# Decoder layer: causal attention, graph attention, and a gated mixture-of-experts feed-forward

A Trainium2 kernel in raw Bass, and a series of changes to it. Each change is traced through the code, then its result is given.

The kernel gives each engine its own program and orders the engines by counting semaphores alone. A loop over 76 slots carries 64 graph-attention units, one per slot, with the attention of later batches, the router and the first feed-forward steps spread over fixed slots by tables such as `SCORES_AT` and `GATE_EXP_AT` and by `FFN_AT`. The feed-forward part is a list `FFN` of 56 steps over weight loads: SP loads each weight set into one of three `wraw` slots and each step's gates into one of four `cb` slots, and Pool splits the weights into high and low parts. PE multiplies, Scalar applies `Silu` and rounds, and Vector runs `hidden(n)` to form the gated hidden values that `down(n)` accumulates in PSUM banks 0 to 3. The remaining steps and the two output normalisations follow the slot loop.

## The inputs

The reference program's inputs, by name, type and shape:

~~~text
x: float32 [4, 256, 256]
ctx_512: float32 [4, 256, 64]
L0_attn_w_qkv: float32 [768, 256]
L0_attn_b_qkv: float32 [768]
L0_attn_w_out: float32 [256, 256]
L0_attn_b_out: float32 [256]
L0_xattn_W0: float32 [8, 64, 32]
L0_xattn_a_self0: float32 [8, 32]
L0_xattn_a_neigh0: float32 [8, 32]
L0_xattn_b0: float32 [8, 32]
L0_xattn_W1: float32 [8, 256, 32]
L0_xattn_a_self1: float32 [8, 32]
L0_xattn_a_neigh1: float32 [8, 32]
L0_xattn_b1: float32 [8, 32]
L0_ffn_gate_w: float32 [16, 256]
L0_ffn_expert_gate_w: float32 [16, 176, 256]
L0_ffn_expert_up_w: float32 [16, 176, 256]
L0_ffn_expert_down_w: float32 [16, 256, 176]
L0_ffn_shared_gate_w: float32 [704, 256]
L0_ffn_shared_up_w: float32 [704, 256]
L0_ffn_shared_down_w: float32 [256, 704]
L0_ffn_shared_expert_gate_w: float32 [1, 256]
~~~

## The kernel

This version passes the check below. Parts that the changes do not touch are left out, as marked.

~~~python
import concourse.bass as bass
from concourse import mybir
from contextlib import ExitStack
B, T, D = 4, 256, 256
P = 128
NT = T // P
KD = D // P
NH, DH = 16, 16
SLOT = 64
VS = 32
CF, GH, GO = 64, 8, 32
PTS, ALS, ATS = 8, 5, 8
NE, FE, FS, TOPK = 16, 176, 704, 4
NG = NE + 1
NGP = NG + 1
NF = -(-(NE * FE + FS) // P)
NTT = B * NT
CHUNK = 512
NCH = B * T // CHUNK
EPS = 1e-5
NEG = -1e30
MASK_SCALE = 1e10
CAUSAL = P + T
SMX = 3 * DH + 2
BLOCKS = ((0, 0), (1, 0), (0, 1), (1, 1), (2, 0), (3, 0), (2, 1), (3, 1))
UNITS = 8 * len(BLOCKS)
SLOTS = UNITS + 12
PROJECT_AT = {5: (2, 0), 6: (2, 1), 7: (2, 2), 15: (3, 0), 16: (3, 1), 17: (3, 2)}
ROTATE_AT = {7: (2, 0), 8: (2, 1), 18: (3, 0), 19: (3, 1)}
TURN_AT = {9: 2, 26: 3}
SCORES_AT = {0: (1, 2, 5), 1: (1, 5, 8), 10: (2, 0, 1), 11: (2, 1, 2), 12: (2, 2, 3), 13: (2, 3, 4), 14: (2, 4, 6),
             15: (2, 6, 8), 27: (3, 0, 2), 28: (3, 2, 3), 29: (3, 3, 4), 30: (3, 4, 6), 31: (3, 6, 8)}
MAXIMA_AT = {2: 1, 16: 2, 32: 3}
EXPS_AT = {3: (1, 0, 2), 4: (1, 2, 4), 5: (1, 4, 6), 6: (1, 6, 8), 17: (2, 0, 1), 18: (2, 1, 2), 19: (2, 2, 3),
           20: (2, 3, 4), 21: (2, 4, 6), 22: (2, 6, 8), 33: (3, 0, 2), 34: (3, 2, 3), 35: (3, 3, 4), 36: (3, 4, 6),
           37: (3, 6, 8)}
VALUES_AT = {4: (1, 0, 1), 5: (1, 1, 2), 6: (1, 2, 3), 7: (1, 3, 4), 19: (2, 0, 1), 21: (2, 1, 2), 22: (2, 2, 3),
             23: (2, 3, 4), 34: (3, 0, 1), 36: (3, 1, 2), 37: (3, 2, 3), 38: (3, 3, 4)}
SUMS_AT = {5: (1, 0), 7: (1, 1), 21: (2, 0), 23: (2, 1), 36: (3, 0), 38: (3, 1)}
HEADS_AT = {7: 1, 24: 2, 38: 3}
OUT_AT = {7: 1, 25: 2, 39: 3}
NORM_AT = {7: 1, 26: 2, 39: 3}
XB_AT = {3: 1, 20: 2, 34: 3}
PREPARE_AT = {24: 4, 32: 5}
SPLIT_AT = {49: 0, 53: 1, 57: 2}
TURN_LOGITS_AT = {40: 0, 71: 1}
CENTER_AT = {41: 0, 71: 1}
GATE_EXP_AT = {41: 0, 72: 1}
BEST_AT = {45: 0, 72: 1}
GATES_AT = {46: 0, 73: 1}
TURN_GATES_AT = {48: 0, 74: 1}
def score_bank(i, u):
    if i == 0:
        return u % 2 * 4
    return 6 if i == 1 and u in (0, 2, 4) else 0
def turn_bank(i, n):
    return (0, 1, 4, 5)[n % 4] if i == 0 else n % 2 + (6 if i == 1 else 0)
def project_bank(i, piece):
    return piece if i == 0 else (6, 7, 6)[piece] if i == 1 else 3
AHEAD = 14
FFN_AT = UNITS - 1
LOADS = [(j, (0,)) for j in range(AHEAD)]
for j in range(AHEAD, NF):
    LOADS += [(j, (0, 1))] + ([(j - AHEAD, (1,))] if j < NF - 2 else [])
LOADS += [(AHEAD - 2, (1,)), (AHEAD - 1, (1,))]
FFN = [(w, j, c) for w, (j, cs) in enumerate(LOADS) for c in cs]
LAST = {w: n for n, (w, j, c) in enumerate(FFN)}
WSL, GSL = 3, 4
OUT_STEP = max(n for n, step in enumerate(FFN) if step[2] == 0) + 2
def ffn_bank(n):
    return 6 if n >= 3 and n % 2 else 4
def bank_free(n):
    return n if n < 3 else 0 if n == 3 else n - 1
def experts(j):
    e = min(j * P // FE, NE)
    return e, P if e == NE else min(P, (e + 1) * FE - j * P)
def gate_loads(n):
    return sum(1 if experts(FFN[k][1])[1] == P else 2 for k in range(n % GSL, n + 1, GSL))
class Steps:
    def __init__(self, eng, sem):
        self.eng, self.sem, self.n = eng, sem, 0
    def mark(self, ins):
        ins.then_inc(self.sem, 1)
        self.n += 1
    def wait(self):
        self.eng.wait_ge(self.sem, self.n)
    def link(self, ins):
        self.mark(ins)
        self.wait()
def decoder_layer(nc, xT, x, ctxT, wqkvT, bqkv, woT, bo, W0f, W0r, A0, b0, W1f, W1r, A1, b1,
# ... lines 91 to 93 left out
    ALU = mybir.AluOpType
    ACT = mybir.ActivationFunctionType
    AX = mybir.AxisListType
    ctx = ExitStack()
    with ctx:
        def sb(name, shape, dt=f32):
            return ctx.enter_context(nc.sbuf_tensor(name, shape, dt))
        def sem(name):
            return ctx.enter_context(nc.semaphore(name))
        PS = ctx.enter_context(nc.psum_tensor("PS", [P, 8, 512], f32))
# ... lines 104 to 139 left out
        rstd = sb("rstd", [P, NT])
        mhalf = sb("mhalf", [P, NTT])
        idle_p = sb("idle_p", [P, 1])
        w0r_sb = sb("w0r_sb", [P, KD, CF])
        a0_sb = sb("a0_sb", [P, KD, 2 * GH])
        a1_sb = sb("a1_sb", [P, KD, 2 * GH])
        WC = D + 2 * GH
# ... lines 147 to 186 left out
        gates = nc.dram_tensor("gates", [NG, B * T], f32, kind="Internal").ap()
        WJ = 4 * P + D
# ... lines 189 to 199 left out
        def keys_turned(i, half):
            if i % 2 == 0:
                return k3T[:, 4 * half:4 * half + 4, :].rearrange("p (k c) n -> p k c n", c=2)
            over = (x2T_hi, x2T_lo)[half]
            return over[:, :, 2 * T:4 * T].rearrange("p k (c n) -> p k c n", n=T)
        def routed(half):
            return PS[:, 2, 0:NTT // 2 * NGP].rearrange("p (t g) -> p t g", g=NGP)
# ... lines 207 to 210 left out
        def wlo(slot, cols):
            return wlo_a[:, slot, cols] if slot < 2 else wlo_b[:, cols]
# ... lines 213 to 215 left out
        names = """tables_loaded consts_loaded wqkv_loaded att_w_loaded gat_w_loaded router_w_loaded xT_loaded xres_loaded ctx_loaded
# ... lines 217 to 219 left out
            sums_copied sums_ps on_ready oT_ps oT_ready xb_ready y_ready y_used var_ready rstd_ready
            sc_ps st2_ready stT_ps stT_ready feat_ps feat_ready z_ready lr_done v_masked
            alpha_ready aT_ps aT_ready gpv_done gacc_copied gfeat_ps gneg_ready gexp_ready gh_ready ghT_ps ghT_ready
            logit_ps logit_copied logits_turned gate_centered gate_exp comb_ready combT_ps combT_ready gates_stored cb_loaded0 cb_loaded1 cb_loaded2
            cb_loaded3 w_loaded0 w_loaded1 w_loaded2 w_split wd_split pool_step g_ready u_ready silu_done u_used c_used hid_rounded hid_ready
            down_done var3_ready rstd3_ready out_ready out_stored dve_step""".split()
        S = {n: sem(n) for n in names}
        block = ctx.enter_context(nc.Block())
        def unit(n):
            b = n // 8
            g, layer = BLOCKS[b]
            return b, g, layer, n % 8 // 2, n % 2
        @block.sync
        def _(sp):
            def load_x(i, after):
                sp.wait_ge(S["proj_ps"], after)
                sp.dma_start(xT_sb[:], xT[i]).then_inc(S["xT_loaded"], 16)
            def load_residual(i):
                sp.wait_ge(S["y_used"], i)
                sp.dma_start(xres[:], x[i]).then_inc(S["xres_loaded"], 16)
            def place_maxima(i):
                sp.wait_ge(S["negmT_ready"], i + 1)
                for odd in range(2):
                    for part in range(2):
                        row, first = SLOT * odd + 3 * DH + part, (2 * odd + part) * (NH // 2)
                        sp.dma_start(q3T[row:row + 1, i % 2, :, :].bitcast(f32),
                                     negmT[first:first + NH // 2, :].bitcast(f32)).then_inc(S["negT_loaded"], 16)
            def load_hidden(w):
                if w >= WSL:
                    sp.wait_ge(S["wd_split"], w - WSL + 1)
                sp.dma_start(wraw[:, w % WSL, :], ffnW[LOADS[w][0]]).then_inc(S[f"w_loaded{w % WSL}"], 16)
            def store_gates(half):
                sp.wait_ge(S["combT_ready"], half + 1)
                cols = slice(half * CHUNK, (half + 1) * CHUNK)
                sp.dma_start(gates[:, cols], combT[:, cols]).then_inc(S["gates_stored"], 16)
                sp.wait_ge(S["gates_stored"], 16 * (half + 1))
            def load_gates(n):
                w, j, c = FFN[n]
                if n >= GSL:
                    sp.wait_ge(S["c_used"], n - GSL + 1)
                cols = slice(c * CHUNK, (c + 1) * CHUNK)
                e, first = experts(j)
                done = S[f"cb_loaded{n % GSL}"]
                sp.dma_start(cb[0:first, n % GSL, :], gates[e:e + 1, cols].partition_broadcast(first)).then_inc(done, 16)
                if first < P:
                    sp.dma_start(cb[first:P, n % GSL, :],
                                 gates[e + 1:e + 2, cols].partition_broadcast(P - first)).then_inc(done, 16)
            sp.dma_start(xT_sb[:], xT[0]).then_inc(S["xT_loaded"], 16)
            for dst, src in ((rope_sb[:], rope_cs), (identf[:], ident), (maskq[:], causal_q)):
# ... lines 269 to 275 left out
                sp.dma_start(dst, src).then_inc(S["gat_w_loaded"], 16)
            load_x(1, 3)
            place_maxima(0)
            load_x(2, 6)
            load_residual(1)
            place_maxima(1)
            load_residual(2)
            load_x(3, 9)
            place_maxima(2)
            load_residual(3)
            place_maxima(3)
            sp.wait_ge(S["pv_done"], 4 * B)
            for w in range(WSL):
                load_hidden(w)
            store_gates(0)
            for w in range(WSL, 2 * WSL):
                load_hidden(w)
            sp.wait_ge(S["z_ready"], UNITS)
            for n in range(GSL):
                load_gates(n)
            for n in range(GSL, len(FFN)):
                w = FFN[n - GSL][0]
                if n == AHEAD + 1:
                    store_gates(1)
                load_gates(n)
                if LAST[w] == n - GSL and w + 2 * WSL < len(LOADS):
                    load_hidden(w + 2 * WSL)
            for t in range(NTT):
                sp.wait_ge(S["out_ready"], t + 1)
                sp.dma_start(out[t], y3[:, t, :]).then_inc(S["out_stored"], 16)
            sp.wait_ge(S["out_stored"], 16 * NTT)
        @block.gpsimd
        def _(pool):
            def padding(a):
                return a[:, :, :].bitcast(f32).rearrange("p t (h s) -> p t h s", s=SLOT)
            pool.memset(mhalf[:], -0.5).then_inc(S["setup_zero"], 1)
            pool.memset(onehot[:].bitcast(f32), 0.0).then_inc(S["spread_zero"], 1)
            pool.memset(nsT[:].bitcast(f32), 0.0).then_inc(S["spread_zero"], 1)
            pool.memset(padding(q3)[:, :, :, 3 * DH:SLOT], 0.0).then_inc(S["setup_zero"], 1)
            pool.memset(padding(k3)[:, :, :, 3 * DH:SMX], 1.0).then_inc(S["setup_zero"], 1)
            pool.memset(padding(k3)[:, :, :, SMX:SLOT], 0.0).then_inc(S["setup_zero"], 1)
            vflat = vaug[:, :, :, :, :].rearrange("p a t h v -> p (a t h) v")
# ... lines 318 to 322 left out
            def sines(i, t):
                pool.wait_ge(S["qk_biased"], NT * i + t + 1)
                table = rope_sb[:, t, 1, :].unsqueeze(1).broadcast_to([P, 2 * NH, DH])
                pool.tensor_tensor(t2[:, t, :].rearrange("p (h d) -> p h d", d=DH),
                                   qk[:, t, :].rearrange("p (h d) -> p h d", d=DH),
                                   table, ALU.mult).then_inc(S["t2_ready"], 1)
# ... lines 329 to 348 left out
                pool.tensor_tensor(gw_lo[:], gw_sb[:], gw_hi[:].bitcast(f32), ALU.subtract)
                pool.tensor_tensor(w1l[:], w1c[:], w1h[:].bitcast(f32), ALU.subtract).then_inc(S["gat_w_ready"], 1)
            def add_output_bias(i):
                pool.wait_ge(S["xres_loaded"], 16 * (i + 1))
                pool.tensor_tensor(xb[:], xres[:], bo_sb[:].unsqueeze(1).broadcast_to([P, NT, D]),
                                   ALU.add).then_inc(S["xb_ready"], 1)
            def mask_pair(i, a):
                pool.wait_ge(S["exp_done"], 8 * i + a + 1)
                h = 2 * a % PTS
                blocks = pT[:, h:h + 2, 0:2 * P]
                pool.affine_select(blocks, blocks, [[0, 2], [0, 2], [1, P]], ALU.is_ge, 0.0, base=0,
                                   channel_multiplier=-1).then_inc(S["masked"], 1)
            def inverse_deviation(n):
                pool.wait_ge(S["var_ready"], n + 1)
                pool.tensor_tensor(rstd[:], vareps[:], mhalf[:, 0:NT], ALU.pow).then_inc(S["rstd_ready"], 1)
            chain = Steps(pool, S["pool_step"])
            def split_part(cols, w, done):
                slot = w % WSL
                if w >= WSL:
                    pool.tensor_tensor(idle_p[:], mhalf[:, 0:1], mhalf[:, 0:1], ALU.mult)
                chain.link(pool.tensor_copy(whi[:, slot, cols], wraw[:, slot, cols]))
                pool.tensor_tensor(wlo(slot, cols), wraw[:, slot, cols], whi[:, slot, cols].bitcast(f32),
                                   ALU.subtract).then_inc(S[done], 1)
            def split_gate_up(w):
                pool.wait_ge(S[f"w_loaded{w % WSL}"], 16 * (w // WSL + 1))
                if w >= WSL:
                    pool.wait_ge(S["u_ready"], LAST[w - WSL] + 1)
                split_part(slice(0, 4 * P), w, "w_split")
            def split_down(w):
                if w >= WSL:
                    pool.wait_ge(S["down_done"], LAST[w - WSL] + 1)
                split_part(slice(4 * P, WJ), w, "wd_split")
            sines(0, 0)
            sines(0, 1)
# ... lines 383 to 387 left out
            pool.tensor_tensor(ctx_lo, ctx_sb, ctx_hi.bitcast(f32), ALU.subtract).then_inc(S["ctx_split"], 1)
            split_graph_weights()
            pool.wait_ge(S["att_w_loaded"], 48)
            add_output_bias(0)
            sines(1, 0)
            sines(1, 1)
            for a in range(6):
                mask_pair(0, a)
            split_keys(1, 0)
            for a in range(6, 8):
                mask_pair(0, a)
            split_keys(1, 1)
            inverse_deviation(0)
            normed = 1
            for n in range(SLOTS):
                if n > FFN_AT:
                    w = n - FFN_AT - 1 + WSL
                    split_gate_up(w)
                    if w > WSL:
                        split_down(w - 1)
                if n in EXPS_AT:
                    i, first, end = EXPS_AT[n]
                    for a in range(first, end):
                        mask_pair(i, a)
                if n in XB_AT:
                    add_output_bias(XB_AT[n])
                if n in NORM_AT:
                    inverse_deviation(normed)
                    normed += 1
                if n in ROTATE_AT:
                    sines(*ROTATE_AT[n])
                if n - 1 in ROTATE_AT:
                    split_keys(*ROTATE_AT[n - 1])
                if n % 8 == 3 and 11 <= n < UNITS + 8 and BLOCKS[n // 8 - 1][1] == 1:
                    inverse_deviation(normed)
                    normed += 1
                if n in SPLIT_AT:
                    pool.wait_ge(S["st_ready"], 8 * B)
                    pool.wait_ge(S["pv_done"], 4 * B)
                    pool.wait_ge(S["z_ready"], n)
                    split_gate_up(SPLIT_AT[n])
                    split_down(SPLIT_AT[n])
            for w in range(SLOTS - FFN_AT - 1 + WSL, len(LOADS)):
                split_gate_up(w)
                split_down(w - 1)
            split_down(len(LOADS) - 1)
            for c in range(NCH):
                tiles = slice(4 * c, 4 * c + 4)
                pool.wait_ge(S["var3_ready"], c + 1)
                pool.tensor_tensor(rstd3[:, tiles], ve3[:, tiles], mhalf[:, tiles],
                                   ALU.pow).then_inc(S["rstd3_ready"], 1)
        @block.scalar
        def _(act):
            act.dma_start(wqkv_sb[:], wqkvT).then_inc(S["wqkv_loaded"], 16)
            for dst, src in ((bqkv_sb[:], bqkv.partition_broadcast(P)), (wo_sb[:], woT),
                             (bo_sb[:], bo.partition_broadcast(P))):
                act.dma_start(dst, src).then_inc(S["att_w_loaded"], 16)
            for dst, src in ((w0r_sb[:], W0r), (a0_sb[:], A0), (w0c[:, 0:D], W0f),
                             (b01[:, 0, :], b0), (b01[:, 1, :], b1)):
                act.dma_start(dst, src).then_inc(S["gat_w_loaded"], 16)
            act.dma_start(gw_sb[:], gwT).then_inc(S["router_w_loaded"], 16)
            act.wait_ge(S["consts_loaded"], 16 * 2)
            act.wait_ge(S["spread_zero"], 1)
            for t in range(NT):
                act.activation(onehot[0:2 * GH, :, t * P:(t + 1) * P], stage_n, ACT.Copy).then_inc(S["sel_ready"], 1)
            def turned_qk(i, n):
                act.wait_ge(S["qkT_ps"], 8 * i + n + 1)
                t, half, which = n // 4, n % 2, (n % 4) // 2
                cols = slice(t * P, (t + 1) * P)
                if which == 0:
                    dst = q3T[:, i % 2, 4 * half:4 * half + 4, cols].rearrange("p (k c) n -> p k c n", c=2)
# ... lines 459 to 471 left out
            def attention_sums(i, half):
                act.wait_ge(S["pv_done"], 4 * i + 2 * half + 2)
                act.activation(sums[:, half, :], PS[:, 2, :], ACT.Copy).then_inc(S["sums_copied"], 1)
            def attention_out(i):
                act.wait_ge(S["oT_ps"], i + 1)
                act.activation(oT[:], PS[:, 2, :].rearrange("p (k t) -> p k t", k=KD), ACT.Copy).then_inc(S["oT_ready"], 1)
            def features(b):
                act.wait_ge(S["feat_ps"], b + 1)
                act.activation(feat[:, BLOCKS[b][0] % 2, :, :, :].rearrange("p t h o -> p (t h o)"), PS[:, 3, :],
                               ACT.Copy).then_inc(S["feat_ready"], 1)
            def leak(n):
                act.wait_ge(S["z_ready"], n + 1)
                if n >= ALS:
                    act.wait_ge(S["aT_ps"], n - ALS + 1)
                act.activation(al[:, n % ALS, :, :].rearrange("p r c -> p (r c)"), PS[:, 4 + n % 2, :],
                               ACT.Copy).then_inc(S["lr_done"], 1)
            def exps(n):
                b, g, layer, pair, t = unit(n)
# ... lines 490 to 495 left out
            def feature_sums(b):
                act.wait_ge(S["gpv_done"], 2 * (b + 1))
                if b:
                    act.wait_ge(S["gfeat_ps"], b)
                act.activation(gacc[:], PS[:, 7, :], ACT.Copy).then_inc(S["gacc_copied"], 1)
            def elu_exp(b):
                act.wait_ge(S["gneg_ready"], b + 1)
                act.activation(gneg[:], gneg[:], ACT.Exp).then_inc(S["gexp_ready"], 1)
            def copy_logits(g):
                act.wait_ge(S["logit_ps"], g + 1)
                if g == 2:
                    act.wait_ge(S["logits_turned"], 1)
                act.activation(logitsT[:, g % 2 * T:(g % 2 + 1) * T], PS[0:NGP, 3, 0:T], ACT.Copy).then_inc(S["logit_copied"], 1)
            def gate_exps(half):
                tiles = slice(4 * half, 4 * half + 4)
                act.wait_ge(S["gate_centered"], half + 1)
                act.activation(r_b[:, tiles, :], r_a[:, tiles, :], ACT.Exp).then_inc(S["gate_exp"], 1)
                act.activation(r_t[:, tiles], routed(half)[:, :, NE], ACT.Exp, scale=-1.0).then_inc(S["gate_exp"], 1)
            def silu(n):
                act.wait_ge(S["g_ready"], n + 1)
                if n >= 2:
                    act.wait_ge(S["u_used"], n - 1)
                act.activation(sg[:, n % 2, :], PS[:, ffn_bank(n), :], ACT.Silu).then_inc(S["silu_done"], 1)
            def round_hidden(n):
                act.wait_ge(S["c_used"], n + 1)
                if n >= 2:
                    act.wait_ge(S["down_done"], n - 1)
                act.activation(hid_hi[:, n % 2, :], hid[:, n % 2, :], ACT.Copy).then_inc(S["hid_rounded"], 1)
# ... lines 524 to 585 left out
        def _(pe):
# ... lines 587 to 595 left out
            def project_qk(i, t, bank):
                for k in range(KD):
                    mm = pe.matmul(PS[:, bank, :], xT_sb[:, k, t * P:(t + 1) * P], wqkv_sb[:, k, 0:2 * D],
                                   start=(k == 0), stop=(k == KD - 1))
                mm.then_inc(S["proj_ps"], 1)
            def project_v(i, bank):
                for t in range(NT):
                    for k in range(KD):
                        mm = pe.matmul(PS[:, bank, t * D:(t + 1) * D], xT_sb[:, k, t * P:(t + 1) * P],
                                       wqkv_sb[:, k, 2 * D:3 * D], start=(k == 0), stop=(k == KD - 1))
                mm.then_inc(S["proj_ps"], 1)
            def project(i, piece):
# ... lines 608 to 619 left out
                else:
                    project_v(i, project_bank(i, piece))
            def turn_qk(i, first=0, end=8):
                deep = 2 if i else 4
                for n in range(first, end):
# ... lines 625 to 667 left out
            def turn_maxima(i):
                pe.wait_ge(S["negm_ready"], i + 1)
                for t in range(NT):
                    mm = pe.transpose(PS[0:2 * NH, 0, t * P:(t + 1) * P], negm2[:, t, :].bitcast(f32), identf[:])
                mm.then_inc(S["negmT_ps"], 1)
# ... lines 673 to 767 left out
            def spread(n):
# ... lines 769 to 771 left out
                else:
                    pe.wait_ge(S["lr_done"], n - 1)
                if n % 8 == 0:
                    pe.wait_ge(S["stT_ready"], b + 1)
# ... lines 776 to 779 left out
                pe.matmul(PS[:, bank, :], nsT[:, par, T + t * P:T + (t + 1) * P],
                          onehot[:, 2 * pair:2 * pair + 2, :].rearrange("p r c -> p (r c)"),
                          start=False, stop=True, skip_group_check=True).then_inc(S["z_ready"], 1)
            def turn_alpha(n):
                pe.wait_ge(S["alpha_ready"], n + 1)
# ... lines 785 to 792 left out
            def weigh_features(m):
# ... lines 794 to 801 left out
                for k in range(NT):
                    for h in range(4):
                        units = aT[:, first + h // 2 * 2:first + h // 2 * 2 + 2, h % 2 * 2 + k, :]
                        mm = pe.matmul(PS[GO * h:GO * (h + 1), 7, half * T:(half + 1) * T].rearrange("p (t c) -> p t c", t=NT),
                                       feat[:, g % 2, k, 4 * half + h, :], units, start=(k == 0), stop=(k == NT - 1),
# ... lines 807 to 853 left out
            def gate_up(n):
                w, j, c = FFN[n]
                slot = w % WSL
                pe.wait_ge(S["w_split"], w + 1)
                if n == 0:
                    pe.wait_ge(S["lr_done"], UNITS)
                elif n == 3:
                    pe.wait_ge(S["aT_ready"], UNITS)
                    pe.wait_ge(S["gacc_copied"], len(BLOCKS))
                for which, used, ready in ((0, "silu_done", "g_ready"), (1, "u_used", "u_ready")):
                    bank = ffn_bank(n) + which
                    if bank_free(n):
                        pe.wait_ge(S[used], bank_free(n))
                    s = 0
                    for k in range(KD):
                        cols = slice((2 * which + k) * P, (2 * which + k + 1) * P)
                        for lhs, a in ((whi[:, slot, cols], x2T_hi), (whi[:, slot, cols], x2T_lo), (wlo(slot, cols), x2T_hi)):
                            mm = pe.matmul(PS[:, bank, :], lhs, a[:, k, c * CHUNK:(c + 1) * CHUNK],
                                           start=(s == 0), stop=(s == 3 * KD - 1))
                            s += 1
                    mm.then_inc(S[ready], 1)
            def down(n):
                w, j, c = FFN[n]
                slot, cols = w % WSL, slice(4 * P, WJ)
                first = n == 0 if c == 0 else n == AHEAD + 1
                last = n == OUT_STEP - 2 if c == 0 else n == len(FFN) - 1
                pe.wait_ge(S["hid_ready"], n + 1)
                pe.wait_ge(S["wd_split"], w + 1)
                if first:
                    pe.wait_ge(S["combT_ready"], c + 1)
                for t in range(CHUNK // P):
                    bank, out_cols = 2 * c + t // 2, slice((t % 2) * D, (t % 2 + 1) * D)
                    for s, (a, wd) in enumerate(((hid_hi, whi[:, slot, cols]), (hid_lo, whi[:, slot, cols]),
                                                 (hid_hi, wlo(slot, cols)))):
                        mm = pe.matmul(PS[:, bank, out_cols], a[:, n % 2, t * P:(t + 1) * P], wd,
                                       start=(first and s == 0 and t % 2 == 0), stop=(last and s == 2),
                                       skip_group_check=True)
                mm.then_inc(S["down_done"], 1)
            pe.wait_ge(S["wqkv_loaded"], 16)
            pe.wait_ge(S["xT_loaded"], 16)
# ... lines 894 to 938 left out
            scores(1, 1)
            for n in range(SLOTS):
                if 0 < n <= UNITS:
                    turn_alpha(n - 1)
                if n in EXPS_AT:
                    i, first, end = EXPS_AT[n]
                    scoresT(i, first)
                if n in VALUES_AT:
                    j, q0, q1 = VALUES_AT[n]
# ... lines 948 to 1010 left out
        def _(dve):
            chain = Steps(dve, S["dve_step"])
            def fold_weights():
                dve.wait_ge(S["gat_fold_ps"], 1)
                chain.mark(dve.tensor_copy(w0c[:, D:WC], PS[0:CF, 6, 0:2 * GH]))
                chain.mark(dve.tensor_copy(w1c[:, :, D:WC], PS[:, 7, 0:KD * 2 * GH].rearrange("p (k c) -> p k c", k=KD)))
                chain.wait()
                dve.tensor_copy(gmin[:, 0, 0:1], mhalf[:, 0:1]).then_inc(S["fold_copied"], 1)
            def add_bias(i, piece):
                dve.wait_ge(S["proj_ps"], 3 * i + piece + 1)
# ... lines 1021 to 1032 left out
            def rotate(i, t):
                dve.wait_ge(S["qk_biased"], NT * i + t + 1)
                cosines = rope_sb[:, t, 0, :].unsqueeze(1).broadcast_to([P, 2 * NH, DH])
                chain.link(dve.tensor_tensor(t1[:, t, :].rearrange("p (h d) -> p h d", d=DH),
                                             qk[:, t, :].rearrange("p (h d) -> p h d", d=DH),
                                             cosines, ALU.mult))
                dve.wait_ge(S["t2_ready"], NT * i + t + 1)
                c = t1[:, t, :].rearrange("p (h f e) -> p h f e", e=2, f=DH // 2)
                s = t2[:, t, :].rearrange("p (h f e) -> p h f e", e=2, f=DH // 2)
                dve.tensor_tensor(rot[:, t, :, 0:DH // 2], c[:, :, :, 0], s[:, :, :, 1], ALU.add)
                dve.tensor_tensor(rot[:, t, :, DH // 2:DH], c[:, :, :, 1], s[:, :, :, 0],
                                  ALU.add).then_inc(S["rot_ready"], 1)
                dve.wait_ge(S["rot_ready"], NT * i + t + 1)
                qv = q3[:, t, :].rearrange("p (h s) -> p h s", s=SLOT)
                src = rot[:, t, 0:NH, :]
                dve.tensor_copy(qv[:, :, 0:DH], src).then_inc(S["q3_hi"], 1)
                dve.tensor_copy(qv[:, :, 2 * DH:3 * DH], src)
                dve.wait_ge(S["q3_hi"], NT * i + t + 1)
                dve.tensor_tensor(qv[:, :, DH:2 * DH], src, qv[:, :, 0:DH].bitcast(f32),
                                  ALU.subtract).then_inc(S["q3_ready"], 1)
            def row_maxima(i, u):
                dve.wait_ge(S["s_ready"], 8 * i + u + 1)
                b = score_bank(i, u)
                dve.tensor_reduce(negm[:, 0, 2 * u:2 * u + 2], PS[:, b:b + 2, 0:P], AX.X, ALU.max, negate=True)
                dve.tensor_reduce(negm[:, 1, 2 * u:2 * u + 2], PS[:, b:b + 2, P:CAUSAL], AX.X, ALU.max,
                                  negate=True).then_inc(S["smax_done"], 1)
# ... lines 1059 to 1065 left out
            def turned_maxima(i):
                dve.wait_ge(S["negmT_ps"], i + 1)
                if i:
                    dve.wait_ge(S["negT_loaded"], 16 * 4 * i)
                dve.tensor_copy(negmT[:], PS[0:2 * NH, 0, 0:T]).then_inc(S["negmT_ready"], 1)
# ... lines 1071 to 1097 left out
            def mask(i, count):
                chain.link(normed(count, resid1, x1[:, i]))
                chain.link(dve.tensor_scalar(mk[:, i % 2], x1[:, i], 1.0, -MASK_SCALE, ALU.subtract, ALU.mult))
# ... lines 1101 to 1108 left out
            def turned_scores(b):
                dve.wait_ge(S["stT_ps"], b + 1)
                if b >= 2:
                    dve.wait_ge(S["z_ready"], 8 * (b - 1))
                elif b == 0:
                    dve.wait_ge(S["spread_zero"], 2)
                dve.tensor_copy(nsT[0:2 * GH, BLOCKS[b][0] % 2, :], PS[0:2 * GH, 3, :]).then_inc(S["stT_ready"], 1)
            def mask_and_min(n):
                b, g, layer, pair, t = unit(n)
                dve.wait_ge(S["lr_done"], n + 1)
                al2 = al[:, n % ALS, :, :].rearrange("p r c -> p (r c)")
                chain.link(dve.scalar_tensor_tensor(al2, al2, 0.2, al2, ALU.mult, ALU.min))
                for r in range(2):
                    c = t * GH + 2 * pair + r
                    a = al[:, n % ALS, r, :]
                    ins = dve.tensor_tensor_reduce(out=a, in0=a, in1=mk[:, g % 2, t, :], scale=1.0, scalar=3.4e38,
                                                   op0=ALU.add, op1=ALU.min, accum_out=gmin[:, g % 2, c:c + 1])
                ins.then_inc(S["v_masked"], 1)
# ... lines 1127 to 1132 left out
            def divide(b):
# ... lines 1134 to 1137 left out
                chain.link(dve.tensor_tensor(gy[:].rearrange("p t (h o) -> p t h o", o=GO),
                                             PS[:, 3, :].rearrange("p (t h o) -> p t h o", t=NT, o=GO),
                                             grec[:].unsqueeze(3).broadcast_to([P, NT, GH, GO]), ALU.mult))
                dve.tensor_scalar(gneg[:], gy[:], 0.0, None, ALU.min).then_inc(S["gneg_ready"], 1)
            def layer_out(b):
                g, layer = BLOCKS[b]
# ... lines 1144 to 1161 left out
            def wide(a):
                return a.unsqueeze(2).broadcast_to([P, NTT // 2, NE])
            def center_logits(half):
                tiles = slice(4 * half, 4 * half + 4)
                dve.wait_ge(S["logits_turned"], half + 1)
                logits = routed(half)[:, :, 0:NE]
                chain.link(dve.tensor_reduce(r_s[:, tiles], logits, AX.X, ALU.max))
                dve.tensor_tensor(r_a[:, tiles, :], logits, wide(r_s[:, tiles]), ALU.subtract).then_inc(S["gate_centered"], 1)
            def best_experts(half):
                tiles = slice(4 * half, 4 * half + 4)
                a, b, c, total, best = r_a[:, tiles, :], r_b[:, tiles, :], r_c[:, tiles, :], r_s[:, tiles], top8[:, tiles, :]
                r = chain
                dve.wait_ge(S["gate_exp"], 2 * half + 2)
                r.link(dve.tensor_reduce(total, b, AX.X, ALU.add))
                r.link(dve.reciprocal(total, total))
                r.link(dve.tensor_tensor(a, b, wide(total), ALU.mult))
                for t in range(NTT // 2):
                    ins = dve.max(best[:, t, :], a[:, t, :])
                r.link(ins)
                fourth = best[:, :, TOPK - 1]
                r.mark(dve.tensor_tensor(b, a, wide(fourth), ALU.is_gt))
                r.mark(dve.tensor_tensor(c, a, wide(fourth), ALU.is_equal))
                r.wait()
            def share_gates(half):
# ... lines 1186 to 1199 left out
                r.link(dve.reciprocal(total, total))
                r.mark(dve.tensor_tensor(comb[:, tiles, 0:NE], b, wide(total), ALU.mult))
                r.link(dve.tensor_scalar(r_t[:, tiles], r_t[:, tiles], 1.0, None, ALU.add))
                dve.reciprocal(comb[:, tiles, NE], r_t[:, tiles]).then_inc(S["comb_ready"], 1)
            def turned_gates(half):
                dve.wait_ge(S["combT_ps"], half + 1)
                dve.tensor_copy(combT[:, half * CHUNK:(half + 1) * CHUNK], PS[0:NG, 1 + half, :]).then_inc(S["combT_ready"], 1)
            def hidden(n):
                buf, loaded = n % 2, S[f"cb_loaded{n % GSL}"]
                dve.wait_ge(S["silu_done"], n + 1)
                dve.wait_ge(S["u_ready"], n + 1)
                dve.tensor_tensor(hu[:, buf, :], PS[:, ffn_bank(n) + 1, :], sg[:, buf, :], ALU.mult).then_inc(S["u_used"], 1)
                dve.wait_ge(S["u_used"], n + 1)
                dve.wait_ge(loaded, 16 * gate_loads(n))
                dve.tensor_tensor(hid[:, buf, :], cb[:, n % GSL, :], hu[:, buf, :], ALU.mult).then_inc(S["c_used"], 1)
                if n >= 2:
                    dve.wait_ge(S["down_done"], n - 1)
                dve.wait_ge(S["hid_rounded"], n + 1)
                dve.tensor_tensor(hid_lo[:, buf, :], hid[:, buf, :], hid_hi[:, buf, :].bitcast(f32),
                                  ALU.subtract).then_inc(S["hid_ready"], 1)
            def output_moments(c):
                dve.wait_ge(S["down_done"], max(n for n, step in enumerate(FFN) if step[2] == c) + 1)
                for b in range(2 * c, 2 * c + 2):
                    chain.mark(dve.tensor_tensor(res3[:, 2 * b:2 * b + 2, :],
                                                 PS[:, b, :].rearrange("p (t d) -> p t d", d=D),
                                                 x2[:, 2 * b:2 * b + 2, :], ALU.add))
                chain.wait()
                tiles = range(4 * c, 4 * c + 4)
                for t in tiles:
                    chain.mark(dve.bn_stats(stats3[:, t, :], res3[:, t, :]))
                chain.wait()
                for t in tiles:
                    chain.mark(dve.bn_aggr(mv3[:, t, :], stats3[:, t, :]))
                chain.wait()
                dve.tensor_scalar(ve3[:, 4 * c:4 * c + 4], mv3[:, 4 * c:4 * c + 4, 1], EPS, None,
                                  ALU.add).then_inc(S["var3_ready"], 1)
            def normed_output(c):
                dve.wait_ge(S["rstd3_ready"], c + 1)
                for t in range(4 * c, 4 * c + 4):
                    dve.tensor_scalar(y3[:, t, :], res3[:, t, :], mv3[:, t, 0:1], rstd3[:, t:t + 1],
                                      ALU.subtract, ALU.mult).then_inc(S["out_ready"], 1)
            dve.wait_ge(S["setup_zero"], 6)
# ... lines 1242 to 1257 left out
            turned_scores(0)
            rotate(1, 0)
            rotate(1, 1)
            split_scores(1)
            turned_scores(1)
            attention_over_sums(0)
            first_residual(0)
            dve.wait_ge(S["consts_loaded"], 16 * 2)
            dve.wait_ge(S["sel_ready"], 2)
            dve.wait_ge(S["ctx_split"], 2)
            mask(0, 0)
            mask_and_min(0)
            row_maxima(1, 0)
            count = 1
            for n in range(SLOTS):
                if n > FFN_AT:
                    hidden(n - FFN_AT - 1)
                late = OUT_AT.get(n) and OUT_AT.get(n) == NORM_AT.get(n)
                if n + 1 < UNITS and not late:
                    mask_and_min(n + 1)
                if n == 0:
                    row_maxima(1, 1)
                if n in NORM_AT and OUT_AT.get(n) != NORM_AT[n]:
                    mask(NORM_AT[n], count)
                    count += 1
                if n % 8 == 4 and 12 <= n < UNITS + 8 and BLOCKS[n // 8 - 1][1]:
                    g = BLOCKS[n // 8 - 1][0]
                    normed(count, resid2, x2[:, NT * g:NT * (g + 1), :]).then_inc(S["gh_ready"], 1)
                    count += 1
                if 0 < n <= UNITS:
                    turned_alpha(n - 1)
                if n in SCORES_AT:
                    i, first, end = SCORES_AT[n]
                    for u in range(first, end):
                        row_maxima(i, u)
                    if end == 8:
                        split_maxima(i)
                if n in MAXIMA_AT:
                    turned_maxima(MAXIMA_AT[n])
                if n % 8 == 2 and 10 <= n < UNITS + 8:
                    divide(n // 8 - 1)
                if n in PREPARE_AT:
                    split_scores(PREPARE_AT[n])
                if n - 1 in PREPARE_AT:
                    turned_scores(PREPARE_AT[n - 1])
                if n % 8 == 3 and 11 <= n < UNITS + 8:
                    layer_out(n // 8 - 1)
                if n % 8 == 4 and 12 <= n < UNITS + 8:
                    turned_layer_out(n // 8 - 1)
                if n % 8 == 5 and 13 <= n < UNITS + 8 and BLOCKS[n // 8 - 1][1] == 0:
                    split_scores(n // 8 + 1)
                    turned_scores(n // 8 + 1)
                if n in PROJECT_AT:
                    add_bias(*PROJECT_AT[n])
                if n in HEADS_AT:
                    attention_over_sums(HEADS_AT[n])
                if n in OUT_AT:
                    first_residual(OUT_AT[n])
                if late:
                    mask(NORM_AT[n], count)
                    count += 1
                    mask_and_min(n + 1)
                if n in ROTATE_AT:
                    rotate(*ROTATE_AT[n])
                if n in CENTER_AT:
                    center_logits(CENTER_AT[n])
                if n in BEST_AT:
                    best_experts(BEST_AT[n])
                if n in GATES_AT:
                    share_gates(GATES_AT[n])
                if n in TURN_GATES_AT:
                    turned_gates(TURN_GATES_AT[n])
            for n in range(SLOTS - FFN_AT - 1, len(FFN)):
                hidden(n)
                if n == OUT_STEP:
                    output_moments(0)
                if n == OUT_STEP + 1:
                    normed_output(0)
            dve.wait_ge(S["gh_ready"], len(BLOCKS))
            output_moments(1)
            normed_output(1)
def layouts(np, a):
    c = np.ascontiguousarray
    def rows(w):
        return c(w.reshape(-1, P, w.shape[-1]).transpose(1, 0, 2))
# ... lines 1343 to 1366 left out
    out["gwT"] = rows(router)
    hidden = NF * P
    wide = []
    for kind in ("gate", "up"):
        w = np.zeros((hidden, D), np.float32)
        w[0:NE * FE] = a[f"L0_ffn_expert_{kind}_w"].reshape(NE * FE, D)
        w[NE * FE:NE * FE + FS] = a[f"L0_ffn_shared_{kind}_w"]
        wide.append(w.reshape(NF, P, KD, P).transpose(0, 3, 2, 1).reshape(NF, P, KD * P))
    w = np.zeros((hidden, D), np.float32)
    w[0:NE * FE] = a["L0_ffn_expert_down_w"].transpose(0, 2, 1).reshape(NE * FE, D)
    w[NE * FE:NE * FE + FS] = a["L0_ffn_shared_down_w"].T
    wide.append(w.reshape(NF, P, D))
    out["ffnW"] = c(np.concatenate(wide, axis=2))
    return out
def constants(np, bf16):
# ... lines 1382 to 1393 left out
    for h in range(GH):
        node[:, h, h] = 1.0
    expert = np.minimum(np.arange(NF * P) // FE, NE)
    gates = np.zeros((3, NG, NF * P), np.float32)
    gates[:, expert, np.arange(NF * P)] = 1.0
    reset = np.ones((P, NTT, NE), np.float32)
# ... lines 1400 to 1410 left out
_ORDER = ["xT", "x", "ctxT", "wqkvT", "bqkv", "woT", "bo", "W0f", "W0r", "A0", "b0", "W1f", "W1r", "A1", "b1",
          "gwT", "ffnW", "rope_cs", "causal_q", "causal_k", "ident", "head_sel", "node_onehot", "gate_sel",
          "scan_reset"]
def kernel(**inputs):
# ... lines 1415 to 1422 left out
    for name in _ORDER:
        a = np.ascontiguousarray(arrays[name])
        sent[f"in_{name}"] = a
        args.append(nc.dram_tensor(f"in_{name}", a.shape, mybir.dt.from_np(a.dtype), kind="ExternalInput").ap())
    out = nc.dram_tensor("out_0", (NTT, P, D), mybir.dt.float32, kind="ExternalOutput").ap()
# ... lines 1428 to 1431 left out
~~~

## The check

Each version is built for the chip and then run in the instruction-level simulator with its race detector on. The run must end, and the outputs must be finite and agree with the reference within bounds. A version can fail by a data race (a PSUM bank conflict among them), a semaphore race, a deadlock, NaN or inf, wrong values, a read of memory that it has not written, or a refusal by the build. The simulator fills memory that was never written with NaN and refuses most reads of bytes that still belong to an earlier tile.

## Change 1, to the kernel above

This one passes the check and is taken as given; a later change starts from it.

~~~diff
--- before.py
+++ after.py
@@ -45,7 +45,7 @@
 SPLIT_AT = {49: 0, 53: 1, 57: 2}
 TURN_LOGITS_AT = {40: 0, 71: 1}
 CENTER_AT = {41: 0, 71: 1}
-GATE_EXP_AT = {41: 0, 72: 1}
+GATE_EXP_AT = {41: 0, 71: 1}
 BEST_AT = {45: 0, 72: 1}
 GATES_AT = {46: 0, 73: 1}
 TURN_GATES_AT = {48: 0, 74: 1}
@@ -288,18 +288,16 @@
             for w in range(WSL):
                 load_hidden(w)
             store_gates(0)
-            for w in range(WSL, 2 * WSL):
-                load_hidden(w)
             sp.wait_ge(S["z_ready"], UNITS)
             for n in range(GSL):
                 load_gates(n)
             for n in range(GSL, len(FFN)):
                 w = FFN[n - GSL][0]
+                if LAST[w] == n - GSL and w + WSL < len(LOADS):
+                    load_hidden(w + WSL)
                 if n == AHEAD + 1:
                     store_gates(1)
                 load_gates(n)
-                if LAST[w] == n - GSL and w + 2 * WSL < len(LOADS):
-                    load_hidden(w + 2 * WSL)
             for t in range(NTT):
                 sp.wait_ge(S["out_ready"], t + 1)
                 sp.dma_start(out[t], y3[:, t, :]).then_inc(S["out_stored"], 16)
@@ -424,7 +422,7 @@
                 if n in SPLIT_AT:
                     pool.wait_ge(S["st_ready"], 8 * B)
                     pool.wait_ge(S["pv_done"], 4 * B)
-                    pool.wait_ge(S["z_ready"], n)
+                    pool.wait_ge(S["lr_done"], n)
                     split_gate_up(SPLIT_AT[n])
                     split_down(SPLIT_AT[n])
             for w in range(SLOTS - FFN_AT - 1 + WSL, len(LOADS)):
@@ -1270,8 +1268,6 @@
             row_maxima(1, 0)
             count = 1
             for n in range(SLOTS):
-                if n > FFN_AT:
-                    hidden(n - FFN_AT - 1)
                 late = OUT_AT.get(n) and OUT_AT.get(n) == NORM_AT.get(n)
                 if n + 1 < UNITS and not late:
                     mask_and_min(n + 1)
@@ -1321,6 +1317,8 @@
                     rotate(*ROTATE_AT[n])
                 if n in CENTER_AT:
                     center_logits(CENTER_AT[n])
+                if n > FFN_AT:
+                    hidden(n - FFN_AT - 1)
                 if n in BEST_AT:
                     best_experts(BEST_AT[n])
                 if n in GATES_AT:
~~~

## Change 2, on top of change 1

This one passes the check and is taken as given; some later changes start from it.

~~~diff
--- before.py
+++ after.py
@@ -398,11 +398,6 @@
             inverse_deviation(0)
             normed = 1
             for n in range(SLOTS):
-                if n > FFN_AT:
-                    w = n - FFN_AT - 1 + WSL
-                    split_gate_up(w)
-                    if w > WSL:
-                        split_down(w - 1)
                 if n in EXPS_AT:
                     i, first, end = EXPS_AT[n]
                     for a in range(first, end):
@@ -422,10 +417,15 @@
                 if n in SPLIT_AT:
                     pool.wait_ge(S["st_ready"], 8 * B)
                     pool.wait_ge(S["pv_done"], 4 * B)
-                    pool.wait_ge(S["lr_done"], n)
+                    pool.wait_ge(S["z_ready"], n)
                     split_gate_up(SPLIT_AT[n])
                     split_down(SPLIT_AT[n])
-            for w in range(SLOTS - FFN_AT - 1 + WSL, len(LOADS)):
+                if n > FFN_AT + 2:
+                    w = n - FFN_AT - 3 + WSL
+                    split_gate_up(w)
+                    if w > WSL:
+                        split_down(w - 1)
+            for w in range(SLOTS - FFN_AT - 3 + WSL, len(LOADS)):
                 split_gate_up(w)
                 split_down(w - 1)
             split_down(len(LOADS) - 1)
~~~

## Change 3, on top of change 2

~~~diff
--- before.py
+++ after.py
@@ -66,6 +66,7 @@
 FFN = [(w, j, c) for w, (j, cs) in enumerate(LOADS) for c in cs]
 LAST = {w: n for n, (w, j, c) in enumerate(FFN)}
 WSL, GSL = 3, 4
+SECOND = min(n for n, step in enumerate(FFN) if step[2] == 1)
 OUT_STEP = max(n for n, step in enumerate(FFN) if step[2] == 0) + 2
 def ffn_bank(n):
     return 6 if n >= 3 and n % 2 else 4
@@ -291,13 +292,14 @@
             sp.wait_ge(S["z_ready"], UNITS)
             for n in range(GSL):
                 load_gates(n)
-            for n in range(GSL, len(FFN)):
-                w = FFN[n - GSL][0]
-                if LAST[w] == n - GSL and w + WSL < len(LOADS):
+            for n in range(2, len(FFN)):
+                w = FFN[n - 2][0]
+                if w + WSL < len(LOADS):
                     load_hidden(w + WSL)
-                if n == AHEAD + 1:
+                if n == SECOND:
                     store_gates(1)
-                load_gates(n)
+                if n >= GSL:
+                    load_gates(n)
             for t in range(NTT):
                 sp.wait_ge(S["out_ready"], t + 1)
                 sp.dma_start(out[t], y3[:, t, :]).then_inc(S["out_stored"], 16)
@@ -359,6 +361,11 @@
             def inverse_deviation(n):
                 pool.wait_ge(S["var_ready"], n + 1)
                 pool.tensor_tensor(rstd[:], vareps[:], mhalf[:, 0:NT], ALU.pow).then_inc(S["rstd_ready"], 1)
+            def output_deviations(c):
+                tiles = slice(4 * c, 4 * c + 4)
+                pool.wait_ge(S["var3_ready"], c + 1)
+                pool.tensor_tensor(rstd3[:, tiles], ve3[:, tiles], mhalf[:, tiles],
+                                   ALU.pow).then_inc(S["rstd3_ready"], 1)
             chain = Steps(pool, S["pool_step"])
             def split_part(cols, w, done):
                 slot = w % WSL
@@ -428,12 +435,10 @@
             for w in range(SLOTS - FFN_AT - 3 + WSL, len(LOADS)):
                 split_gate_up(w)
                 split_down(w - 1)
+                if w == OUT_STEP + 1:
+                    output_deviations(0)
             split_down(len(LOADS) - 1)
-            for c in range(NCH):
-                tiles = slice(4 * c, 4 * c + 4)
-                pool.wait_ge(S["var3_ready"], c + 1)
-                pool.tensor_tensor(rstd3[:, tiles], ve3[:, tiles], mhalf[:, tiles],
-                                   ALU.pow).then_inc(S["rstd3_ready"], 1)
+            output_deviations(1)
         @block.scalar
         def _(act):
             act.dma_start(wqkv_sb[:], wqkvT).then_inc(S["wqkv_loaded"], 16)
@@ -873,7 +878,7 @@
             def down(n):
                 w, j, c = FFN[n]
                 slot, cols = w % WSL, slice(4 * P, WJ)
-                first = n == 0 if c == 0 else n == AHEAD + 1
+                first = n == 0 if c == 0 else n == SECOND
                 last = n == OUT_STEP - 2 if c == 0 else n == len(FFN) - 1
                 pe.wait_ge(S["hid_ready"], n + 1)
                 pe.wait_ge(S["wd_split"], w + 1)
~~~

The change issues weight loads from trip n = 2 on without the `LAST` test, names the second chunk's first step `SECOND`, and moves the first `rstd3` computation into Pool's tail loop. Two things are to be checked: whether `load_hidden` is called exactly once for each load, and whether `w == OUT_STEP + 1` occurs in that loop, so that `normed_output(0)` gets its `rstd3_ready`.

`LOADS` still contains entries `(j, (0, 1))`, so one load can serve two steps: steps 14 and 15 of `FFN` both have w = 14. The new loop takes `w = FFN[n - 2][0]` and calls `load_hidden(w + WSL)` on every trip where `w + WSL < len(LOADS)`. Trips n = 16 and n = 17 therefore both issue load 17, into `wraw` slot 17 % 3 = 2. Each waits for `wd_split` >= 17 - 3 + 1, already reached when the second comes, and `load_gates(16)` between them waits for `c_used`, not for `w_loaded2`. The Trainium skill's page "DMA: Bandwidth & Descriptors" lets a later DMA on one queue finish its write before an earlier one, so the two writes race.

The bytes are equal, but a chip is harmed too: the second copy lifts `w_loaded2` to 112, the count `split_gate_up(20)` waits for, without load 20.

Pool's tail loop runs w from 13 to 41, while `OUT_STEP + 1` is 55. `output_deviations(0)` never runs, and `normed_output(0)` would wait forever for `rstd3_ready`. That stall lies at step 55, long after trip 17, so the race is met first.

Verdict: it fails with a data race.

Result: the version failed with a data race.

~~~text
RaceCondition: Single-core race (core 0)
WRITE(pT) without proper synchronization with prior op WRITE(pT) that updates w_loaded2 to 96, but this WRITE only waited on w_loaded2 >= 80. Both are SDMA packets (numbered per (queue, engine) ring, over the whole run, in the order their producers registered them): prior is packets on HWDGE queue of SP (qSPDynamicHW) engines 0,1,2,3,4,5,6,7,8,9,10,11,12,13,14,15 (#80 on engine 0); current is packets on HWDGE queue of SP (qSPDynamicHW) engines 0,1,2,3,4,5,6,7,8,9,10,11,12,13,14,15 (#82 on engine 0): same ring (engine 0), but no packet from #80 up to (not including) #82 carries DMB or WB, and a [cut]
[cut]
~~~

## Change 4, on top of change 2

~~~diff
--- before.py
+++ after.py
@@ -57,15 +57,12 @@
     return (0, 1, 4, 5)[n % 4] if i == 0 else n % 2 + (6 if i == 1 else 0)
 def project_bank(i, piece):
     return piece if i == 0 else (6, 7, 6)[piece] if i == 1 else 3
-AHEAD = 14
 FFN_AT = UNITS - 1
-LOADS = [(j, (0,)) for j in range(AHEAD)]
-for j in range(AHEAD, NF):
-    LOADS += [(j, (0, 1))] + ([(j - AHEAD, (1,))] if j < NF - 2 else [])
-LOADS += [(AHEAD - 2, (1,)), (AHEAD - 1, (1,))]
+LOADS = [(j, (c,)) for c in range(NCH) for j in range(NF)]
 FFN = [(w, j, c) for w, (j, cs) in enumerate(LOADS) for c in cs]
 LAST = {w: n for n, (w, j, c) in enumerate(FFN)}
 WSL, GSL = 3, 4
+SECOND = min(n for n, step in enumerate(FFN) if step[2] == 1)
 OUT_STEP = max(n for n, step in enumerate(FFN) if step[2] == 0) + 2
 def ffn_bank(n):
     return 6 if n >= 3 and n % 2 else 4
@@ -291,11 +288,11 @@
             sp.wait_ge(S["z_ready"], UNITS)
             for n in range(GSL):
                 load_gates(n)
-            for n in range(GSL, len(FFN)):
-                w = FFN[n - GSL][0]
-                if LAST[w] == n - GSL and w + WSL < len(LOADS):
+            for n in range(2, len(FFN)):
+                w = FFN[n - 2][0]
+                if w + WSL < len(LOADS):
                     load_hidden(w + WSL)
-                if n == AHEAD + 1:
+                if n == SECOND:
                     store_gates(1)
                 load_gates(n)
             for t in range(NTT):
@@ -359,6 +356,11 @@
             def inverse_deviation(n):
                 pool.wait_ge(S["var_ready"], n + 1)
                 pool.tensor_tensor(rstd[:], vareps[:], mhalf[:, 0:NT], ALU.pow).then_inc(S["rstd_ready"], 1)
+            def output_deviations(c):
+                tiles = slice(4 * c, 4 * c + 4)
+                pool.wait_ge(S["var3_ready"], c + 1)
+                pool.tensor_tensor(rstd3[:, tiles], ve3[:, tiles], mhalf[:, tiles],
+                                   ALU.pow).then_inc(S["rstd3_ready"], 1)
             chain = Steps(pool, S["pool_step"])
             def split_part(cols, w, done):
                 slot = w % WSL
@@ -428,12 +430,10 @@
             for w in range(SLOTS - FFN_AT - 3 + WSL, len(LOADS)):
                 split_gate_up(w)
                 split_down(w - 1)
+                if w == OUT_STEP + 1:
+                    output_deviations(0)
             split_down(len(LOADS) - 1)
-            for c in range(NCH):
-                tiles = slice(4 * c, 4 * c + 4)
-                pool.wait_ge(S["var3_ready"], c + 1)
-                pool.tensor_tensor(rstd3[:, tiles], ve3[:, tiles], mhalf[:, tiles],
-                                   ALU.pow).then_inc(S["rstd3_ready"], 1)
+            output_deviations(1)
         @block.scalar
         def _(act):
             act.dma_start(wqkv_sb[:], wqkvT).then_inc(S["wqkv_loaded"], 16)
@@ -873,7 +873,7 @@
             def down(n):
                 w, j, c = FFN[n]
                 slot, cols = w % WSL, slice(4 * P, WJ)
-                first = n == 0 if c == 0 else n == AHEAD + 1
+                first = n == 0 if c == 0 else n == SECOND
                 last = n == OUT_STEP - 2 if c == 0 else n == len(FFN) - 1
                 pe.wait_ge(S["hid_ready"], n + 1)
                 pe.wait_ge(S["wd_split"], w + 1)
~~~

The change runs the FFN chunk by chunk, loading every weight tile once per chunk, starts SP's steady loop at step 2, and moves the first `rstd3` computation into Pool's tail loop. Two things are to be checked: whether `output_deviations(0)` is reached where its `var3_ready` wait can be met, and whether each step's gates enter `cb` once, so that `cb_loaded` counts match `gate_loads`.

`LOADS` now has 56 entries and w equals n, so `OUT_STEP` is 27 + 2 = 29 and Pool's tail loop, w from 13 to 55, meets `w == OUT_STEP + 1` at 30. By then `split_gate_up(30)` and `split_down(29)` are issued. `output_moments(0)` raises `var3_ready` after `hidden(29)`, with `down_done` >= 28, and needs only loads up to 29. `normed_output(0)` comes after `hidden(30)`, whose gate and up weights are already split. This wait can be met.

`for n in range(GSL)` calls `load_gates` for 0 to 3. The next loop starts at n = 2 and still calls `load_gates(n)` without a condition, so steps 2 and 3 are loaded again. For n = 2 the wait on `c_used` is skipped, because 2 < `GSL`; both calls write `cb[0:96, 2, :]`, and nothing waits on `cb_loaded2` between them. The Trainium skill's page "DMA: Bandwidth & Descriptors" gives no completion order for such DMAs: a data race. A chip is harmed as well: step 2 now adds 64 to `cb_loaded2` instead of 32, and 16 * `gate_loads(6)` is 64, so `hidden(6)` can read `cb` before its gates land.

Verdict: it fails with a data race.

Result: the version failed with a data race.

~~~text
RaceCondition: Single-core race (core 0)
WRITE(onehot) without proper synchronization with prior op WRITE(onehot) that updates cb_loaded2 to 16, but this WRITE only waited on cb_loaded2 >= 0. Both are SDMA packets (numbered per (queue, engine) ring, over the whole run, in the order their producers registered them): prior is packets on HWDGE queue of SP (qSPDynamicHW) engines 0,1,2,3,4,5,6,7,8,9,10,11,12,13,14,15 (#43 on engine 0); current is packets on HWDGE queue of SP (qSPDynamicHW) engines 0,1,2,3,4,5,6,7,8,9,10,11,12,13,14,15 (#47 on engine 0): same ring (engine 0), but no packet from #43 up to (not including) #47 carries DMB or  [cut]
[cut]
~~~

## Change 5, to the kernel above

~~~diff
--- before.py
+++ after.py
@@ -295,6 +295,8 @@
                 load_gates(n)
             for n in range(GSL, len(FFN)):
                 w = FFN[n - GSL][0]
+                if LAST[w] == n - GSL and w + WSL < len(LOADS):
+                    load_hidden(w + WSL)
                 if n == AHEAD + 1:
                     store_gates(1)
                 load_gates(n)
~~~

The change adds to SP's gate-loading loop a call that loads weight set `w + WSL` when step `n - GSL` is the last use of set `w`, keeping the existing loads. Two things are to be checked: whether a count of `16 * (w // WSL + 1)` on `w_loaded` still means that load `w` has landed, and whether no load writes a `wraw` slot that `split_part` still reads.

SP issues loads 3, 4 and 5 in `for w in range(WSL, 2 * WSL)`, and the kept `load_hidden(w + 2 * WSL)` issues 6 to 41. The added call issues 3 to 41 once more. At n = 4, `w = FFN[0][0]` is 0 and `LAST[0]` is 0, so load 3 goes out a second time, and `w_loaded0` rises to 48 with loads 0, 3 and 3. `split_gate_up(6)` waits for `16 * (6 // 3 + 1)` = 48, so the count no longer means that load 6 has landed.

Both copies of load 3 write `wraw` slot 0 and wait for `wd_split` >= 1, which Pool reached after `split_down(0)` in slot 49. That proves only that load 0 has been read; nothing in front of the second copy waits for the first to land. The Trainium skill's page "DMA: Bandwidth & Descriptors" does not order the writes of two DMAs on one queue, so this is a data race at the second load 3. `split_gate_up(3)`, released by the first copy's count, can also be reading slot 0 while the second copy writes it. The false count makes this wrong on a chip too.

Verdict: it fails with a data race.

Result: the version failed with a data race.

~~~text
RaceCondition: Single-core race (core 0)
WRITE(pT) without proper synchronization with prior op WRITE(pT) that updates w_loaded0 to 32, but this WRITE only waited on w_loaded0 >= 16. Both are SDMA packets (numbered per (queue, engine) ring, over the whole run, in the order their producers registered them): prior is packets on HWDGE queue of SP (qSPDynamicHW) engines 0,1,2,3,4,5,6,7,8,9,10,11,12,13,14,15 (#40 on engine 0); current is packets on HWDGE queue of SP (qSPDynamicHW) engines 0,1,2,3,4,5,6,7,8,9,10,11,12,13,14,15 (#49 on engine 0): same ring (engine 0), but no packet from #40 up to (not including) #49 carries DMB or WB, and a [cut]
[cut]
~~~
